# A change to a kernel

A Trainium2 kernel in raw Bass. Each change is traced through the code before it is run; then its result is given, and at the end why.

## The reference

~~~python
import numpy as np
import jax
import jax.numpy as jnp
def _softmax(x, axis=-1):
    return jax.nn.softmax(x, axis=axis)
def _gelu(x):
    return jax.nn.gelu(x, approximate=True)
def _silu(x):
    return jax.nn.silu(x)
def _sigmoid(x):
    return jax.nn.sigmoid(x)
def _layernorm(x, axis=-1, eps=1e-05):
    m = jnp.mean(x, axis=axis, keepdims=True)
    v = jnp.var(x, axis=axis, keepdims=True)
    return (x - m) / jnp.sqrt(v + eps)
def _scatter_add(tgt, idx, src, axis=0):
    return tgt.at[idx].add(src)
def _segment_sum(src, seg, n):
    return jax.ops.segment_sum(src, seg, n)
kernel_name = 'mk_xattn_ffn_d1_seqx_r8_5beb38'
def setup_inputs(seed: int=0):
    np.random.seed(seed)
    _w = jnp.asarray
    def _rec_inputs():
        import jax
        import jax.numpy as jnp
        _rk = jax.random.key(seed)
        x = -0.0003929 + 0.9999 * jax.random.normal(jax.random.fold_in(_rk, 1), (4, 256, 512), jnp.float32)
        _lenS = 256 - jax.random.randint(jax.random.fold_in(_rk, 7), (4,), 0, max(1, 256 // 4) + 1, jnp.int32)
        _lenS2 = 64 - jax.random.randint(jax.random.fold_in(_rk, 8), (4,), 0, max(1, 64 // 4) + 1, jnp.int32)
        _ctx_1024P = jax.random.normal(jax.random.fold_in(_rk, 11), (4, 16, 128), jnp.float32)
        _ctx_1024c = jax.random.dirichlet(jax.random.fold_in(_rk, 511), 0.3 * jnp.ones((16,), jnp.float32), (4, 64))
        _ctx_1024t = jnp.einsum('bsk,bkd->bsd', _ctx_1024c, _ctx_1024P)
        _ctx_1024t = _ctx_1024t * jax.lax.rsqrt(jnp.mean(jnp.square(_ctx_1024t)) + 1e-12) * 0.953939
        ctx_1024 = -1.39393e-06 + 0.999914 * (_ctx_1024t + 0.3 * jax.random.normal(jax.random.fold_in(_rk, 611), (4, 64, 128), jnp.float32))
        _validS = jnp.arange(256)[None, :] < _lenS[:, None]
        _validS2 = jnp.arange(64)[None, :] < _lenS2[:, None]
        _causal = jnp.tril(jnp.ones((256, 256), dtype=bool))
        mask_SxS2_ff0 = jnp.where(jnp.ones((256, 64), dtype=bool), 0.0, -1000000000.0).astype(jnp.float32)
        return (x, ctx_1024, mask_SxS2_ff0)
    x, ctx_1024, mask_SxS2_ff0 = _rec_inputs()
    def _L0_xattn_setup():
        import math
        import jax, jax.numpy as jnp
        import numpy as np
        N_HEADS = 32
        N_KV_HEADS = 8
        N_REP = N_HEADS // N_KV_HEADS
        HEAD_DIM = 512 // N_HEADS
        key = jax.random.key(seed)
        kq, kk, kv = jax.random.split(key, 3)
        B, S, T = (2, 256, 256)
        q = jax.random.normal(kq, (B, S, N_HEADS * HEAD_DIM), dtype=jnp.float32)
        k = jax.random.normal(kk, (B, T, N_KV_HEADS * HEAD_DIM), dtype=jnp.float32)
        v = jax.random.normal(kv, (B, T, N_KV_HEADS * HEAD_DIM), dtype=jnp.float32)
        mask = jnp.zeros((S, T), dtype=jnp.float32)
        return {'q': q, 'k': k, 'v': v, 'start_pos': 0, 'mask': mask}
    _L0_xattn_all = _L0_xattn_setup()
    _L0_xattn_in = {k: v for k, v in _L0_xattn_all.items() if k in ()}
    del _L0_xattn_all
    def _L0_ffn_setup():
        import jax, jax.numpy as jnp
        import numpy as np
        BS = 128
        FP8_MAX = 448.0
        def act_quant(x):
            T, K = x.shape
            xb = x.reshape(T, K // BS, BS)
            amax = jnp.max(jnp.abs(xb), axis=-1)
            scale = amax / FP8_MAX + 1e-12
            xq = (xb / scale[:, :, None]).reshape(T, K)
            return (xq, scale)
        def linear_dsv3(x, wq, w_scale):
            T, K = x.shape
            N = wq.shape[0]
            xq, xs = act_quant(x)
            xdq = (xq.reshape(T, K // BS, BS) * xs[:, :, None]).reshape(T, K)
            wdq = (wq.reshape(N // BS, BS, K // BS, BS) * w_scale[:, None, :, None]).reshape(N, K)
            return xdq @ wdq.T
        key = jax.random.key(seed)
        ks = jax.random.split(key, 4)
        DIM, INTER = (512, 1792)
        def make_qweight(k, n, m):
            w = jax.random.normal(k, (n, m), dtype=jnp.float32) * 0.02
            wb = w.reshape(n // BS, BS, m // BS, BS)
            amax = jnp.max(jnp.abs(wb), axis=(1, 3))
            scale = amax / FP8_MAX + 1e-12
            wq = (wb / scale[:, None, :, None]).reshape(n, m)
            return (wq, scale)
        x = jax.random.normal(ks[0], (2, 128, DIM), dtype=jnp.float32)
        w1, w1_scale = make_qweight(ks[1], INTER, DIM)
        w3, w3_scale = make_qweight(ks[2], INTER, DIM)
        w2, w2_scale = make_qweight(ks[3], DIM, INTER)
        return {'x': x, 'w1': w1, 'w1_scale': w1_scale, 'w3': w3, 'w3_scale': w3_scale, 'w2': w2, 'w2_scale': w2_scale}
    _L0_ffn_all = _L0_ffn_setup()
    _L0_ffn_in = {k: v for k, v in _L0_ffn_all.items() if k in ('w1', 'w1_scale', 'w3', 'w3_scale', 'w2', 'w2_scale')}
    del _L0_ffn_all
    return {'x': x, 'ctx_1024': ctx_1024, 'mask_SxS2_ff0': mask_SxS2_ff0, 'L0_ffn_w1': _L0_ffn_in['w1'], 'L0_ffn_w1_scale': _L0_ffn_in['w1_scale'], 'L0_ffn_w3': _L0_ffn_in['w3'], 'L0_ffn_w3_scale': _L0_ffn_in['w3_scale'], 'L0_ffn_w2': _L0_ffn_in['w2'], 'L0_ffn_w2_scale': _L0_ffn_in['w2_scale']}
def reference(x, ctx_1024, mask_SxS2_ff0, L0_ffn_w1, L0_ffn_w1_scale, L0_ffn_w3, L0_ffn_w3_scale, L0_ffn_w2, L0_ffn_w2_scale):
    import jax
    import jax.numpy as jnp
    def _L0_xattn_ref(q, k, v, start_pos, mask):
        import math
        import jax, jax.numpy as jnp
        import numpy as np
        N_HEADS = 32
        N_KV_HEADS = 8
        N_REP = N_HEADS // N_KV_HEADS
        HEAD_DIM = 512 // N_HEADS
        b, s, _ = q.shape
        t = k.shape[1]
        xq = q.reshape(b, s, N_KV_HEADS, N_REP, HEAD_DIM)
        xk = k.reshape(b, t, N_KV_HEADS, HEAD_DIM)
        xv = v.reshape(b, t, N_KV_HEADS, HEAD_DIM)
        scores = jnp.einsum('bsgrd,btgd->bgrst', xq, xk) / math.sqrt(HEAD_DIM)
        scores = scores + mask
        probs = jax.nn.softmax(scores.astype(jnp.float32), axis=-1).astype(q.dtype)
        out = jnp.einsum('bgrst,btgd->bsgrd', probs, xv)
        return out.reshape(b, s, N_HEADS * HEAD_DIM)
    def _L0_ffn_ref(x, w1, w1_scale, w3, w3_scale, w2, w2_scale):
        import jax, jax.numpy as jnp
        import numpy as np
        BS = 128
        FP8_MAX = 448.0
        def act_quant(x):
            T, K = x.shape
            xb = x.reshape(T, K // BS, BS)
            amax = jnp.max(jnp.abs(xb), axis=-1)
            scale = amax / FP8_MAX + 1e-12
            xq = (xb / scale[:, :, None]).reshape(T, K)
            return (xq, scale)
        def linear_dsv3(x, wq, w_scale):
            T, K = x.shape
            N = wq.shape[0]
            xq, xs = act_quant(x)
            xdq = (xq.reshape(T, K // BS, BS) * xs[:, :, None]).reshape(T, K)
            wdq = (wq.reshape(N // BS, BS, K // BS, BS) * w_scale[:, None, :, None]).reshape(N, K)
            return xdq @ wdq.T
        B, S, D = x.shape
        xf = x.reshape(-1, D)
        g = linear_dsv3(xf, w1, w1_scale)
        u = linear_dsv3(xf, w3, w3_scale)
        h = jax.nn.silu(g) * u
        y = linear_dsv3(h, w2, w2_scale)
        return y.reshape(B, S, D)
    x = x + _L0_xattn_ref(_layernorm(x, axis=-1), ctx_1024, ctx_1024, 0, mask_SxS2_ff0)
    x = x + _L0_ffn_ref(_layernorm(x, axis=-1), L0_ffn_w1, L0_ffn_w1_scale, L0_ffn_w3, L0_ffn_w3_scale, L0_ffn_w2, L0_ffn_w2_scale)
    return x
_drawn_inputs = setup_inputs
def setup_inputs(seed=0):
    import zlib
    import numpy as np
    out = dict(_drawn_inputs(seed))
    spreads = {'mask_SxS2_ff0': (0.0, 0.649)}
    factors = {'L0_ffn_w1_scale': 8.0, 'L0_ffn_w3_scale': 8.0, 'L0_ffn_w2_scale': 8.0}
    for name, (base, spread) in spreads.items():
        noise = np.random.default_rng([zlib.crc32(name.encode()), seed]).standard_normal(out[name].shape)
        drawn = base * np.exp(spread * noise) if base else spread * noise
        out[name] = jnp.asarray(drawn.astype(out[name].dtype))
    for name, factor in factors.items():
        out[name] = (out[name] * factor).astype(out[name].dtype)
    return out
~~~

## The kernel

This version passes the check below. Parts that the changes do not touch are left out, as marked.

~~~python
from contextlib import ExitStack
import numpy as np
import concourse.bass as bass
from concourse import mybir
F32 = mybir.dt.float32
F32R = mybir.dt.float32r
I32 = mybir.dt.int32
ALU = mybir.AluOpType
ACT = mybir.ActivationFunctionType
AX = mybir.AxisListType
P = 128
B, S, T, D, INTER = 4, 256, 64, 512, 1792
OCTS = D // P
GROUPS = 8
HALVES = T // 32
TB = S // 32
BLOCK = 2 * S
CHUNKS = INTER // P
HALF = CHUNKS // 2
STEPS_A = 3 * HALF
STEPS = STEPS_A + CHUNKS
UNITS = 3 * STEPS
ROUND = 3
RING = 3 * ROUND
STAGE = 3
H_BUFS = ROUND
SEEDS = 3
EPS = 1e-5
RSQRT_MAGIC = float(0x5F3759DF)
class Schedule:
    def __init__(self, front, lead, back, values, octet, norms):
        self.front, self.lead, self.back, self.values, self.octet = front, lead, back, values, octet
        self.mean1, self.var1, self.mean2, self.var2 = norms
    def group(self, slot, shift):
        return self.front.index(slot - shift) if slot - shift in self.front else None
FIRST_SLOT = -18
PLAN = [Schedule([-14, -13, -12, -11, -10, -9, -8, -7], 1, 1, 1, 2, (-18, -16, -4, -2)),
        Schedule([-4, -3, -1, 0, 2, 3, 5, 6], 0, 1, 1, 2, (-12, -9, 10, 12)),
        Schedule([18, 19, 21, 22, 24, 25, 27, 28], 0, 1, 1, 2, (14, 16, 32, 34)),
        Schedule([40, 41, 43, 44, 46, 47, 49, 50], 0, 1, 1, 2, (36, 38, 54, 56))]
FIRST_UNITS = [-8, -7, -6]
def norm(b, which):
    means = sorted([p.mean1 for p in PLAN] + [p.mean2 for p in PLAN])
    return means.index([PLAN[b].mean1, PLAN[b].mean2][which])
def norm_sums(b, which):
    return 2 * sum(norm(c, w) < norm(b, which) for c in range(1, B) for w in range(2))
def chunk_of(n):
    return n % CHUNKS if n < STEPS_A else n - STEPS_A
def tokens_of(n):
    return (0, S) if n < HALF else (S, 2 * S) if CHUNKS <= n < STEPS_A else (0, 2 * S)
def build(nc, xq, xr, kd, vd, mask, sel, scales, w1, w3, w2, out):
    with ExitStack() as ctx:
        def sb(name, shape, dt=F32):
            return ctx.enter_context(nc.sbuf_tensor(name, shape, dt))
        def sem(name):
            return ctx.enter_context(nc.semaphore(name))
# ... lines 57 to 61 left out
        values_ = [sb(f"values_{k}", [P, GROUPS * HALVES, P]) for k in range(2)]
# ... lines 63 to 79 left out
        max_rows = sb("max_rows", [P, S])
        max_pair = sb("max_pair", [P, 2, S])
        shifted_s = sb("shifted_s", [P, 2, HALVES, S])
        e = sb("e", [P, 2, HALVES, S])
        sum16 = sb("sum16", [P, 2, HALVES, TB])
        sum8 = sb("sum8", [P, 2, 2, TB])
        inv8 = sb("inv8", [P, 2, TB])
# ... lines 87 to 97 left out
        bank = [ctx.enter_context(nc.psum_tensor(f"bank{k}", [P, BLOCK], F32)) for k in range(8)]
        y_ps, g_ps, u_ps = bank[0:4], bank[4], bank[5]
        s_alone, a_alone, mean_alone = [g_ps, bank[0], bank[1]], [u_ps, bank[3]], bank[2][:, 0:S]
        s_beside, a_beside, mean_beside = bank[6], bank[7][:, 0:S], bank[7][:, S:2 * S]
        in_const = sem("in_const")
        in_scl = sem("in_scl")
        in_xq = [sem(f"in_xq{k}") for k in range(2)]
# ... lines 105 to 116 left out
        ln_xc = sem("ln_xc")
        ln_sq = sem("ln_sq")
        ln_rstd = sem("ln_rstd")
# ... lines 120 to 124 left out
        s_taken = sem("s_taken")
        e_done = sem("e_done")
        e_summed = sem("e_summed")
        pv_done = sem("pv_done")
        a_taken = sem("a_taken")
        res_done = sem("res_done")
        xn_hi_done = sem("xn_hi_done")
        xn_lo_done = sem("xn_lo_done")
# ... lines 133 to 145 left out
        y_taken = sem("y_taken")
        block = ctx.enter_context(nc.Block())
        @block.sync
        def _(sp):
            def load_query(b):
                if b >= 2:
                    sp.wait_ge(ln_xc, norm(b - 2, 0) + 1)
                sp.dma_start(x_q[b % 2][:, :, :], xq[b, :, :, :]).then_inc(in_xq[b % 2], 16)
            def load_keys(b):
                if b >= 2:
                    sp.wait_ge(s_done, GROUPS * (b - 1))
                sp.dma_start(keys[b % 2][:, :, :], kd[b, :, :, :]).then_inc(in_k[b % 2], 16)
            def load_values(b):
                if b >= 2:
                    sp.wait_ge(pv_done, GROUPS * (b - 1))
                sp.dma_start(values_[b % 2][:, :, :], vd[b, :, :, :]).then_inc(in_v[b % 2], 16)
# ... lines 162 to 169 left out
            def store_block(blk):
                for o in range(OCTS):
                    sp.wait_ge(y_taken, OCTS * blk + o + 1)
                    sp.dma_start(out[blk, :, o, :], res[blk][:, o, :]).then_inc(out_done, 16)
# ... lines 174 to 191 left out
            for u in range(STAGE, UNITS):
                load_unit(u)
                if u == PLAN[1].front[-1] + 4:
                    load_query(3)
                    load_keys(3)
                    load_values(3)
                if u == 3 * STEPS_A + 2 * RING:
                    store_block(0)
            store_block(1)
            sp.wait_ge(out_done, 16 * 2 * OCTS)
        @block.tensor
        def _(pe):
            def stat_alone(which, src):
                for o in range(OCTS):
                    last = pe.matmul(mean_alone, ones[:, :], src[:, o, :], start=(o == 0), stop=(o == OCTS - 1))
                last.then_inc(ln_stat, 1)
            def stat_beside(count):
                pe.wait_ge(ln_sum, count)
                pe.matmul(mean_beside, ones[:, :], fsum1[:, :], start=True, stop=True).then_inc(ln_stat, 1)
            def statistics(b, which, second):
                if b > 0:
                    stat_beside(norm_sums(b, which) + 1 + second)
                elif second:
                    pe.wait_ge(ln_sq, norm(0, which) + 1)
                    stat_alone(which, xsq)
                elif which == 0:
                    pe.wait_ge(in_xq[0], 16)
                    stat_alone(which, x_q[0])
                else:
                    pe.wait_ge(res_done, OCTS)
                    stat_alone(which, res[0][:, :, 0:S])
            def scores(b, g):
                n = GROUPS * b + g
                if g == 0:
                    if b == 0:
                        pe.wait_ge(const_act, 2)
                        pe.wait_ge(mask_done, 1)
                    pe.wait_ge(in_k[b % 2], 16 * (b // 2 + 1))
                    pe.wait_ge(ln_xn, norm(b, 0) + 1)
                    pe.wait_ge(ln_xn_pool, norm(b, 0) + 1)
                if b == 0 and g >= len(s_alone):
                    pe.wait_ge(e_done, n + 1 - len(s_alone))
                if n > GROUPS:
                    pe.wait_ge(s_taken, n - GROUPS)
                dst = s_alone[g % len(s_alone)] if b == 0 else s_beside
                for half in range(HALVES):
                    d = dst[:, half * S:(half + 1) * S]
                    pe.matmul(d, sel_r[:, half, :], mask_split[:, :], start=(half == 0), stop=False,
                              skip_group_check=True)
                    last = pe.matmul(d, keys[b % 2][:, HALVES * g + half, :], xc[b % 2][:, g // 2, :], start=False,
                                     stop=(half == HALVES - 1), skip_group_check=True)
                last.then_inc(s_done, 1)
# ... lines 244 to 248 left out
            def values(b, g):
# ... lines 250 to 252 left out
                if g % 2 == 0 and (b > 0 or o >= 2):
                    pe.wait_ge(a_taken, o if b > 0 else o - 1)
                pe.wait_ge(e_done, GROUPS * b + g + 1)
                dst = a_beside if b > 0 else a_alone[o % 2][:, 0:S]
                for half in range(HALVES):
                    last = pe.matmul(dst, values_[b % 2][:, HALVES * g + half, :], e[:, g % 2, half, :],
                                     start=(g % 2 == 0 and half == 0), stop=(g % 2 == 1 and half == HALVES - 1))
                last.then_inc(pv_done, 1)
            def attention(slot):
                for b, plan in enumerate(PLAN):
                    if slot == plan.mean1:
                        statistics(b, 0, 0)
                    if slot == plan.var1:
                        statistics(b, 0, 1)
                    g = plan.group(slot, -plan.lead)
                    if g is not None:
                        scores(b, g)
                    g = plan.group(slot, plan.values)
                    if g is not None:
                        values(b, g)
                    g = plan.group(slot, 0)
                    if g is not None and b == 0:
                        shift(g)
                    if slot == plan.mean2:
                        statistics(b, 1, 0)
                    if slot == plan.var2:
                        statistics(b, 1, 1)
            def hidden_half(n, like, kind):
                ring, blk, (first, last_) = (3 * like + kind) % RING, like // STEPS_A, tokens_of(like)
                if kind == 0 and like in (0, HALF, STEPS_A):
                    pe.wait_ge(xn_hi_done, [1, 2, 4][(0, HALF, STEPS_A).index(like)])
                pe.wait_ge(w_hi_done, 3 * n + kind + 1)
                pe.wait_ge(w_lo_done, 3 * n + kind + 1)
                if like > 0:
                    pe.wait_ge([tg_done, h_done][kind], n)
                dst = [g_ps, u_ps][kind][:, 0:last_ - first]
                for o in range(OCTS):
                    hi = xn_hi[blk][:, o, first:last_]
                    pe.matmul(dst, w_hi[:, ring, o, :], hi, start=(o == 0), stop=False)
                    pe.matmul(dst, w_lo[:, ring, o, :], hi, start=False, stop=False)
                if kind == 0 and like in (0, HALF, STEPS_A):
                    pe.wait_ge(xn_lo_done, [1, 2, 4][(0, HALF, STEPS_A).index(like)])
                for o in range(OCTS):
                    last = pe.matmul(dst, w_hi[:, ring, o, :], xn_lo[blk][:, o, first:last_], start=False,
                                     stop=(o == OCTS - 1))
                last.then_inc([g_done, u_done][kind], 1)
            def output_step(n, like):
                ring, (first, last_) = (3 * like + 2) % RING, tokens_of(like)
                pe.wait_ge(w_hi_done, 3 * n + 3)
                pe.wait_ge(w_lo_done, 3 * n + 3)
                pe.wait_ge(h_hi_done, n + 1)
                pe.wait_ge(h_lo_done, n + 1)
                hi, lo = [part[:, like % H_BUFS, 0:last_ - first] for part in (h_hi, h_lo)]
                for o in range(OCTS):
                    y = y_ps[o][:, first:last_]
                    pe.matmul(y, w_hi[:, ring, o, :], hi, start=False, stop=False, skip_group_check=True)
                    pe.matmul(y, w_hi[:, ring, o, :], lo, start=False, stop=False, skip_group_check=True)
                    last = pe.matmul(y, w_lo[:, ring, o, :], hi, start=False, stop=False, skip_group_check=True)
                    if like in (STEPS_A - 1, STEPS - 1):
                        last.then_inc(y_octet, 1)
                if like not in (STEPS_A - 1, STEPS - 1):
                    last.then_inc(y_step, 1)
            def seed():
                for o in range(OCTS):
                    pe.matmul(y_ps[o][:, :], zeros[:, 0:P], zeros[:, :], start=True, stop=True,
                              skip_group_check=True)
            def step(n, like):
                hidden_half(n, like, 0)
                if like <= STEPS_A:
                    attention(3 * like)
                hidden_half(n, like, 1)
                if like <= STEPS_A:
                    attention(3 * like + 1)
                if like > 0:
                    output_step(n - 1, like - 1)
                if like == 0:
                    seed()
                if like <= STEPS_A:
                    attention(3 * like + 2)
            pe.wait_ge(const_set, 2)
            for slot in range(FIRST_SLOT, 0):
                attention(slot)
            for n in range(STEPS_A + 1):
                step(n, n)
            pe.wait_ge(y_taken, OCTS)
            seed()
            with pe.Fori(0, (CHUNKS - 2) // ROUND) as r:
                for k in range(ROUND):
                    step(STEPS_A + 1 + ROUND * r + k, STEPS_A + 1 + k)
            step(STEPS - 1, STEPS - 1)
            output_step(STEPS - 1, STEPS - 1)
        @block.vector
        def _(dve):
# ... lines 346 to 362 left out
            def normalise(b, which, dst, scale):
# ... lines 364 to 385 left out
                dve.tensor_tensor(dst[:, 0:half, :], dst[:, 0:half, :],
                                  rstd[:, :].unsqueeze(1).broadcast_to([P, half, S]), ALU.mult).then_inc(ln_xn, 1)
            def sums(b, g):
                dve.wait_ge(e_done, GROUPS * b + g + 1)
                return after(dve.tensor_reduce(sum16[:, g % 2, :, :].rearrange("p h j -> p (h j)"),
                                               e[:, g % 2, :, :].rearrange("p h (a b) -> p (h a) b", b=32), AX.X,
                                               ALU.add, apply_transpose=True))
            def add_halves(g):
                dve.tensor_tensor(sum8[:, g // 2 % 2, g % 2, :], sum16[:, g % 2, 0, :], sum16[:, g % 2, 1, :],
                                  ALU.add).then_inc(e_summed, 1)
            def softmax_steps(b, gf, gb):
                if gf is not None:
# ... lines 398 to 441 left out
            def attention(slot):
                for b, plan in enumerate(PLAN):
                    stream = res[b // 2][:, :, b % 2 * S:b % 2 * S + S]
                    if slot == plan.mean1 - 1 and b > 0:
                        dve.wait_ge(in_xq[b % 2], 16 * (b // 2 + 1))
                        octet_sums(x_q[b % 2])
                    if slot == plan.mean1:
                        centre(b, 0, xc[b % 2], x_q[b % 2][:, :, :])
                    if slot == plan.var1 - 1 and b > 0:
                        dve.wait_ge(ln_sq, norm(b, 0) + 1)
                        octet_sums(xsq)
                    if slot == plan.var1:
                        normalise(b, 0, xc[b % 2], 0.25)
                    softmax_steps(b, plan.group(slot, 0), plan.group(slot, plan.back))
                    g = plan.group(slot, plan.octet)
                    if g is not None and g % 2 == 1:
                        octet(b, g // 2)
                    if slot == plan.mean2 - 1 and b > 0:
                        dve.wait_ge(res_done, OCTS * (b + 1))
                        octet_sums(stream)
                    if slot == plan.mean2:
                        centre(b, 1, xc[2], stream)
                    if slot == plan.var2 - 1 and b > 0:
                        dve.wait_ge(ln_sq, norm(b, 1) + 1)
                        octet_sums(xsq)
                    if slot == plan.var2:
                        normalise(b, 1, xc[2], 1.0)
            def dequantise(n, like, kind):
                if kind == 2 or like >= STEPS:
                    return
                w = w_raw[:, kind, :, :]
                chunk = chunk_of(n) if isinstance(n, int) else n - STEPS_A
                dve.wait_ge(in_w[kind], 16 * (n + 1))
                dve.tensor_tensor(w, w, scl[:, bass.ds(chunk, 1), kind, :].rearrange("p a o -> p (a o)")
                                  .unsqueeze(2).broadcast_to([P, 4, P]), ALU.mult).then_inc(wd_up_done, 1)
# ... lines 477 to 485 left out
            def step(n, like):
                width = tokens_of(like)[1] - tokens_of(like)[0]
                for third in range(3):
                    if third == 1:
                        gate(n, width)
                    if third == 2:
                        hidden(n, like, width)
                    dequantise(n + 1, like + 1, third)
                    if like <= STEPS_A:
                        attention(3 * like + third)
            def output(blk):
                for o in range(OCTS):
                    dve.wait_ge(y_octet, OCTS * blk + o + 1)
                    dve.tensor_tensor(res[blk][:, o, :], y_ps[o][:, :], res[blk][:, o, :],
                                      ALU.add).then_inc(y_taken, 1)
# ... lines 501 to 507 left out
                    if slot == FIRST_UNITS[0]:
                        dve.wait_ge(in_scl, 16)
                    dequantise(0, 0, FIRST_UNITS.index(slot))
            for n in range(STEPS_A + 1):
                step(n, n)
            output(0)
            with dve.Fori(0, (CHUNKS - 2) // ROUND) as r:
                for k in range(ROUND):
                    step(STEPS_A + 1 + ROUND * r + k, STEPS_A + 1 + k)
            step(STEPS - 1, STEPS - 1)
            output(1)
        @block.scalar
        def _(act):
            def attention(slot):
                for b, plan in enumerate(PLAN):
                    if slot == plan.mean1:
                        act.wait_ge(ln_xc, norm(b, 0) + 1)
                        act.activation(xsq[:, :, :], xc[b % 2][:, :, :], ACT.Square).then_inc(ln_sq, 1)
                    g = plan.group(slot, 0)
                    if g is not None:
                        n = GROUPS * b + g
                        if n >= 2:
                            act.wait_ge(pv_done, n - 1)
                            act.wait_ge(e_summed, n - 1)
                        if b == 0:
                            act.wait_ge(s_shifted, n + 1)
                            src = s_alone[g % len(s_alone)].rearrange("p (h s) -> p h s", h=HALVES)
                        else:
                            act.wait_ge(s_taken, n - GROUPS + 1)
                            src = shifted_s[:, g % 2, :, :]
                        act.activation(e[:, g % 2, :, :], src, ACT.Exp).then_inc(e_done, 1)
                    if slot == plan.mean2:
                        act.wait_ge(ln_xc, norm(b, 1) + 1)
                        act.activation(xsq[:, :, :], xc[2][:, :, :], ACT.Square).then_inc(ln_sq, 1)
                    if slot == plan.var2:
                        act.wait_ge(ln_xn, norm(b, 1) + 1)
                        act.wait_ge(ln_xn_pool, norm(b, 1) + 1)
                        act.activation(xn_hi[b // 2][:, :, b % 2 * S:b % 2 * S + S], xc[2][:, :, :],
                                       ACT.Copy).then_inc(xn_hi_done, 1)
            def split_unit(n, like, kind):
                if like >= STEPS:
                    return
                if like >= ROUND:
                    if kind == 2 and like - ROUND == STEPS_A - 1:
                        act.wait_ge(y_octet, OCTS)
                    else:
                        act.wait_ge([g_done, u_done, y_step][kind],
                                    n - ROUND + 1 - (kind == 2 and like - ROUND >= STEPS_A))
                act.wait_ge([wd_up_done, wd_up_done, wd_down_done][kind], [2 * n + 1, 2 * n + 2, n + 1][kind])
                act.activation(w_hi[:, (3 * like + kind) % RING, :, :], w_raw[:, kind, :, :],
                               ACT.Copy).then_inc(w_hi_done, 1)
            def step(n, like):
                width = tokens_of(like)[1] - tokens_of(like)[0]
                for third in range(3):
                    if third == 1:
                        act.wait_ge(g_done, n + 1)
                        act.activation(th[:, 0:width], g_ps[:, 0:width], ACT.Tanh, scale=0.5).then_inc(th_done, 1)
                    if third == 2:
                        act.wait_ge(h_done, n + 1)
                        act.activation(h_hi[:, like % H_BUFS, 0:width], h[:, like % H_BUFS, 0:width],
                                       ACT.Copy).then_inc(h_hi_done, 1)
                    split_unit(n + 1, like + 1, third)
                    if like <= STEPS_A:
                        attention(3 * like + third)
            act.wait_ge(in_const, 32)
            act.activation(sel_r[:, :, :], sel_raw[:, 0:HALVES, :], ACT.Copy).then_inc(const_act, 1)
            act.activation(mask_split[:, :], mask_raw[:, :], ACT.Copy).then_inc(const_act, 1)
            for slot in range(FIRST_SLOT, 0):
                attention(slot)
                if slot in FIRST_UNITS:
                    split_unit(0, 0, FIRST_UNITS.index(slot))
            for n in range(STEPS_A + 1):
                step(n, n)
            with act.Fori(0, (CHUNKS - 2) // ROUND) as r:
                for k in range(ROUND):
                    step(STEPS_A + 1 + ROUND * r + k, STEPS_A + 1 + k)
            step(STEPS - 1, STEPS - 1)
        @block.gpsimd
        def _(pool):
            def low(dst, whole, high):
                return pool.tensor_tensor(dst, whole, high.bitcast(F32), ALU.subtract)
            def normalise(b, which, dst):
# ... lines 590 to 593 left out
            def attention(slot):
                for b, plan in enumerate(PLAN):
                    off = b % 2 * S
                    if slot == plan.var1:
                        normalise(b, 0, xc[b % 2])
                    g = plan.group(slot, plan.octet)
                    if g is not None and g % 2 == 1:
                        o = g // 2
                        if o == 0:
                            pool.wait_ge(in_xr[b], 16)
                        pool.wait_ge(a_taken, OCTS * b + o + 1)
                        stream = res[b // 2][:, o, off:off + S]
                        pool.tensor_tensor(stream, stream, att[:, o % 2, :], ALU.add).then_inc(res_done, 1)
                    if slot == plan.var2:
                        normalise(b, 1, xc[2])
                        pool.wait_ge(xn_hi_done, b + 1)
                        low(xn_lo[b // 2][:, :, off:off + S], xc[2][:, :, :],
                            xn_hi[b // 2][:, :, off:off + S]).then_inc(xn_lo_done, 1)
            def dequantise(n, like):
                w = w_raw[:, 2, :, :]
                chunk = chunk_of(n) if isinstance(n, int) else n - STEPS_A
                pool.wait_ge(in_w[2], 16 * (n + 1))
                pool.tensor_tensor(w, w, scl[:, bass.ds(chunk, 1), 2, :].rearrange("p a o -> p (a o)")
                                   .unsqueeze(2).broadcast_to([P, 4, P]), ALU.mult).then_inc(wd_down_done, 1)
            def split_unit(n, like, kind):
                if like >= STEPS:
                    return
                if kind == 2:
                    dequantise(n, like)
                pool.wait_ge(w_hi_done, 3 * n + kind + 1)
                ring = (3 * like + kind) % RING
                low(w_lo[:, ring, :, :], w_raw[:, kind, :, :], w_hi[:, ring, :, :]).then_inc(w_lo_done, 1)
            def step(n, like):
                width = tokens_of(like)[1] - tokens_of(like)[0]
                for third in range(3):
                    if third == 2:
                        pool.wait_ge(h_hi_done, n + 1)
                        low(h_lo[:, like % H_BUFS, 0:width], h[:, like % H_BUFS, 0:width],
                            h_hi[:, like % H_BUFS, 0:width]).then_inc(h_lo_done, 1)
                    split_unit(n + 1, like + 1, third)
                    if like <= STEPS_A:
                        attention(3 * like + third)
            pool.memset(ones[:, :], 1.0 / D).then_inc(const_set, 1)
            pool.memset(zeros[:, :], 0.0).then_inc(const_set, 1)
            for slot in range(FIRST_SLOT, 0):
                attention(slot)
                if slot in FIRST_UNITS:
                    if slot == FIRST_UNITS[0]:
                        pool.wait_ge(in_scl, 16)
                        pool.tensor_scalar(scl[:, :, 2, :], scl[:, :, 2, :], 0.5, None, ALU.mult).then_inc(scl_done, 1)
                        pool.wait_ge(scl_done, 1)
                    split_unit(0, 0, FIRST_UNITS.index(slot))
            for n in range(STEPS_A + 1):
                step(n, n)
            with pool.Fori(0, (CHUNKS - 2) // ROUND) as r:
                for k in range(ROUND):
                    step(STEPS_A + 1 + ROUND * r + k, STEPS_A + 1 + k)
            step(STEPS - 1, STEPS - 1)
def kernel(x, ctx_1024, mask_SxS2_ff0, L0_ffn_w1, L0_ffn_w1_scale, L0_ffn_w3, L0_ffn_w3_scale,
           L0_ffn_w2, L0_ffn_w2_scale):
    import concourse.bacc as bacc
# ... lines 655 to 691 left out
    args = {name: nc.dram_tensor(f"{name}_dram", a.shape, F32, kind="ExternalInput").ap()
            for name, a in arrays.items()}
    args["out"] = nc.dram_tensor("out_dram", (2, P, OCTS, BLOCK), F32, kind="ExternalOutput").ap()
# ... lines 695 to 699 left out
~~~

## The check

Each version is built for the chip and then run in the instruction-level simulator with its race detector on. The run must end, and the outputs must be finite and agree with the reference within bounds. A version can fail by a data race, a semaphore race, a deadlock, NaN or inf, wrong values, a read of memory that it has not written, or a refusal by the build. The simulator fills memory that was never written with NaN and refuses most reads of bytes that still belong to an earlier tile. The race detector takes semaphore waits and drains, with what follows from them, as order. Queue order serves between TensorE's matmuls and transposes, except in the row-tile case below; on another engine it does not order a compute instruction's write after an earlier compute instruction's read, whatever the distance. It also counts as data races, when nothing orders them, two engines on one PSUM bank and 32-partition quadrant, reads included; two matmuls from different row tiles of one tiling mode into one bank and quadrant; and two Pool instructions in which different Q7 cores both read or both write the same 16 partitions, the cores being counted from each operand's start partition. A wait on an engine's compute instruction covers its earlier compute instructions. Most reads of SBUF or PSUM bytes last written under another tensor's name are refused, padding included.

## Change 1, to the kernel above

~~~diff
--- before.py
+++ after.py
@@ -17,13 +17,15 @@
 BLOCK = 2 * S
 CHUNKS = INTER // P
 HALF = CHUNKS // 2
-STEPS_A = 3 * HALF
-STEPS = STEPS_A + CHUNKS
+BLOCK_STEPS = 3 * HALF
+STEPS = 2 * BLOCK_STEPS
+PLAIN = BLOCK_STEPS + HALF
 UNITS = 3 * STEPS
 ROUND = 3
 RING = 3 * ROUND
 STAGE = 3
 H_BUFS = ROUND
+E_BUFS = 4
 SEEDS = 3
 EPS = 1e-5
 RSQRT_MAGIC = float(0x5F3759DF)
@@ -38,16 +40,20 @@
         Schedule([-4, -3, -1, 0, 2, 3, 5, 6], 0, 1, 1, 2, (-12, -9, 10, 12)),
         Schedule([18, 19, 21, 22, 24, 25, 27, 28], 0, 1, 1, 2, (14, 16, 32, 34)),
         Schedule([40, 41, 43, 44, 46, 47, 49, 50], 0, 1, 1, 2, (36, 38, 54, 56))]
+GATE, HIDDEN = 1, 2
 FIRST_UNITS = [-8, -7, -6]
 def norm(b, which):
     means = sorted([p.mean1 for p in PLAN] + [p.mean2 for p in PLAN])
     return means.index([PLAN[b].mean1, PLAN[b].mean2][which])
+def before(b, slot, steps):
+    return sum((s, c) < (slot, b) for s, c in steps)
 def norm_sums(b, which):
     return 2 * sum(norm(c, w) < norm(b, which) for c in range(1, B) for w in range(2))
 def chunk_of(n):
-    return n % CHUNKS if n < STEPS_A else n - STEPS_A
+    return n % BLOCK_STEPS % CHUNKS
 def tokens_of(n):
-    return (0, S) if n < HALF else (S, 2 * S) if CHUNKS <= n < STEPS_A else (0, 2 * S)
+    m = n % BLOCK_STEPS
+    return (0, S) if m < HALF else (0, 2 * S) if m < CHUNKS else (S, 2 * S)
 def build(nc, xq, xr, kd, vd, mask, sel, scales, w1, w3, w2, out):
     with ExitStack() as ctx:
         def sb(name, shape, dt=F32):
@@ -80,7 +86,7 @@
         max_rows = sb("max_rows", [P, S])
         max_pair = sb("max_pair", [P, 2, S])
         shifted_s = sb("shifted_s", [P, 2, HALVES, S])
-        e = sb("e", [P, 2, HALVES, S])
+        e = sb("e", [P, E_BUFS, HALVES, S])
         sum16 = sb("sum16", [P, 2, HALVES, TB])
         sum8 = sb("sum8", [P, 2, 2, TB])
         inv8 = sb("inv8", [P, 2, TB])
@@ -98,7 +104,7 @@
         bank = [ctx.enter_context(nc.psum_tensor(f"bank{k}", [P, BLOCK], F32)) for k in range(8)]
         y_ps, g_ps, u_ps = bank[0:4], bank[4], bank[5]
         s_alone, a_alone, mean_alone = [g_ps, bank[0], bank[1]], [u_ps, bank[3]], bank[2][:, 0:S]
-        s_beside, a_beside, mean_beside = bank[6], bank[7][:, 0:S], bank[7][:, S:2 * S]
+        s_beside, a_beside, mean_beside = bank[6], bank[7][:, 0:S], bank[6][:, 0:S]
         in_const = sem("in_const")
         in_scl = sem("in_scl")
         in_xq = [sem(f"in_xq{k}") for k in range(2)]
@@ -195,7 +201,7 @@
                     load_query(3)
                     load_keys(3)
                     load_values(3)
-                if u == 3 * STEPS_A + 2 * RING:
+                if u == 3 * BLOCK_STEPS + 2 * RING:
                     store_block(0)
             store_block(1)
             sp.wait_ge(out_done, 16 * 2 * OCTS)
@@ -205,12 +211,15 @@
                 for o in range(OCTS):
                     last = pe.matmul(mean_alone, ones[:, :], src[:, o, :], start=(o == 0), stop=(o == OCTS - 1))
                 last.then_inc(ln_stat, 1)
-            def stat_beside(count):
+            def stat_beside(b, slot, count):
                 pe.wait_ge(ln_sum, count)
+                taken = before(b, slot, [(s, c) for c in range(1, B) for s in PLAN[c].front])
+                if taken > 0:
+                    pe.wait_ge(s_taken, taken)
                 pe.matmul(mean_beside, ones[:, :], fsum1[:, :], start=True, stop=True).then_inc(ln_stat, 1)
-            def statistics(b, which, second):
+            def statistics(b, slot, which, second):
                 if b > 0:
-                    stat_beside(norm_sums(b, which) + 1 + second)
+                    stat_beside(b, slot, norm_sums(b, which) + 1 + second)
                 elif second:
                     pe.wait_ge(ln_sq, norm(0, which) + 1)
                     stat_alone(which, xsq)
@@ -220,7 +229,7 @@
                 else:
                     pe.wait_ge(res_done, OCTS)
                     stat_alone(which, res[0][:, :, 0:S])
-            def scores(b, g):
+            def scores(b, slot, g):
                 n = GROUPS * b + g
                 if g == 0:
                     if b == 0:
@@ -233,6 +242,9 @@
                     pe.wait_ge(e_done, n + 1 - len(s_alone))
                 if n > GROUPS:
                     pe.wait_ge(s_taken, n - GROUPS)
+                if b > 0:
+                    pe.wait_ge(ln_xc, before(b, slot, [(s, c) for c in range(B) for s in (PLAN[c].mean1, PLAN[c].mean2)]))
+                    pe.wait_ge(ln_rstd, before(b, slot, [(s, c) for c in range(B) for s in (PLAN[c].var1, PLAN[c].var2)]))
                 dst = s_alone[g % len(s_alone)] if b == 0 else s_beside
                 for half in range(HALVES):
                     d = dst[:, half * S:(half + 1) * S]
@@ -255,18 +267,18 @@
                 pe.wait_ge(e_done, GROUPS * b + g + 1)
                 dst = a_beside if b > 0 else a_alone[o % 2][:, 0:S]
                 for half in range(HALVES):
-                    last = pe.matmul(dst, values_[b % 2][:, HALVES * g + half, :], e[:, g % 2, half, :],
+                    last = pe.matmul(dst, values_[b % 2][:, HALVES * g + half, :], e[:, g % E_BUFS, half, :],
                                      start=(g % 2 == 0 and half == 0), stop=(g % 2 == 1 and half == HALVES - 1))
                 last.then_inc(pv_done, 1)
             def attention(slot):
                 for b, plan in enumerate(PLAN):
                     if slot == plan.mean1:
-                        statistics(b, 0, 0)
+                        statistics(b, slot, 0, 0)
                     if slot == plan.var1:
-                        statistics(b, 0, 1)
+                        statistics(b, slot, 0, 1)
                     g = plan.group(slot, -plan.lead)
                     if g is not None:
-                        scores(b, g)
+                        scores(b, slot, g)
                     g = plan.group(slot, plan.values)
                     if g is not None:
                         values(b, g)
@@ -274,13 +286,14 @@
                     if g is not None and b == 0:
                         shift(g)
                     if slot == plan.mean2:
-                        statistics(b, 1, 0)
+                        statistics(b, slot, 1, 0)
                     if slot == plan.var2:
-                        statistics(b, 1, 1)
+                        statistics(b, slot, 1, 1)
             def hidden_half(n, like, kind):
-                ring, blk, (first, last_) = (3 * like + kind) % RING, like // STEPS_A, tokens_of(like)
-                if kind == 0 and like in (0, HALF, STEPS_A):
-                    pe.wait_ge(xn_hi_done, [1, 2, 4][(0, HALF, STEPS_A).index(like)])
+                ring, blk, (first, last_) = (3 * like + kind) % RING, like // BLOCK_STEPS, tokens_of(like)
+                comes_in = 2 * blk + 1 + (like % BLOCK_STEPS == HALF) if like % BLOCK_STEPS in (0, HALF) else None
+                if kind == 0 and comes_in:
+                    pe.wait_ge(xn_hi_done, comes_in)
                 pe.wait_ge(w_hi_done, 3 * n + kind + 1)
                 pe.wait_ge(w_lo_done, 3 * n + kind + 1)
                 if like > 0:
@@ -290,8 +303,8 @@
                     hi = xn_hi[blk][:, o, first:last_]
                     pe.matmul(dst, w_hi[:, ring, o, :], hi, start=(o == 0), stop=False)
                     pe.matmul(dst, w_lo[:, ring, o, :], hi, start=False, stop=False)
-                if kind == 0 and like in (0, HALF, STEPS_A):
-                    pe.wait_ge(xn_lo_done, [1, 2, 4][(0, HALF, STEPS_A).index(like)])
+                if kind == 0 and comes_in:
+                    pe.wait_ge(xn_lo_done, comes_in)
                 for o in range(OCTS):
                     last = pe.matmul(dst, w_hi[:, ring, o, :], xn_lo[blk][:, o, first:last_], start=False,
                                      stop=(o == OCTS - 1))
@@ -308,9 +321,9 @@
                     pe.matmul(y, w_hi[:, ring, o, :], hi, start=False, stop=False, skip_group_check=True)
                     pe.matmul(y, w_hi[:, ring, o, :], lo, start=False, stop=False, skip_group_check=True)
                     last = pe.matmul(y, w_lo[:, ring, o, :], hi, start=False, stop=False, skip_group_check=True)
-                    if like in (STEPS_A - 1, STEPS - 1):
+                    if like in (BLOCK_STEPS - 1, STEPS - 1):
                         last.then_inc(y_octet, 1)
-                if like not in (STEPS_A - 1, STEPS - 1):
+                if like not in (BLOCK_STEPS - 1, STEPS - 1):
                     last.then_inc(y_step, 1)
             def seed():
                 for o in range(OCTS):
@@ -318,28 +331,30 @@
                               skip_group_check=True)
             def step(n, like):
                 hidden_half(n, like, 0)
-                if like <= STEPS_A:
+                if like < PLAIN:
                     attention(3 * like)
                 hidden_half(n, like, 1)
-                if like <= STEPS_A:
+                if like < PLAIN:
                     attention(3 * like + 1)
                 if like > 0:
                     output_step(n - 1, like - 1)
                 if like == 0:
                     seed()
-                if like <= STEPS_A:
+                if like < PLAIN:
                     attention(3 * like + 2)
             pe.wait_ge(const_set, 2)
             for slot in range(FIRST_SLOT, 0):
                 attention(slot)
-            for n in range(STEPS_A + 1):
+            for n in range(PLAIN):
                 step(n, n)
-            pe.wait_ge(y_taken, OCTS)
-            seed()
-            with pe.Fori(0, (CHUNKS - 2) // ROUND) as r:
-                for k in range(ROUND):
-                    step(STEPS_A + 1 + ROUND * r + k, STEPS_A + 1 + k)
-            step(STEPS - 1, STEPS - 1)
+                if n == BLOCK_STEPS:
+                    pe.wait_ge(y_taken, OCTS)
+                    seed()
+            for start in (PLAIN, PLAIN + HALF):
+                with pe.Fori(0, HALF // ROUND) as r:
+                    for k in range(ROUND):
+                        step(start + ROUND * r + k, start + k)
+                step(start + HALF - 1, start + HALF - 1)
             output_step(STEPS - 1, STEPS - 1)
         @block.vector
         def _(dve):
@@ -388,7 +403,7 @@
             def sums(b, g):
                 dve.wait_ge(e_done, GROUPS * b + g + 1)
                 return after(dve.tensor_reduce(sum16[:, g % 2, :, :].rearrange("p h j -> p (h j)"),
-                                               e[:, g % 2, :, :].rearrange("p h (a b) -> p (h a) b", b=32), AX.X,
+                                               e[:, g % E_BUFS, :, :].rearrange("p h (a b) -> p (h a) b", b=32), AX.X,
                                                ALU.add, apply_transpose=True))
             def add_halves(g):
                 dve.tensor_tensor(sum8[:, g // 2 % 2, g % 2, :], sum16[:, g % 2, 0, :], sum16[:, g % 2, 1, :],
@@ -470,7 +485,7 @@
                 if kind == 2 or like >= STEPS:
                     return
                 w = w_raw[:, kind, :, :]
-                chunk = chunk_of(n) if isinstance(n, int) else n - STEPS_A
+                chunk = n - (like - chunk_of(like))
                 dve.wait_ge(in_w[kind], 16 * (n + 1))
                 dve.tensor_tensor(w, w, scl[:, bass.ds(chunk, 1), kind, :].rearrange("p a o -> p (a o)")
                                   .unsqueeze(2).broadcast_to([P, 4, P]), ALU.mult).then_inc(wd_up_done, 1)
@@ -486,12 +501,12 @@
             def step(n, like):
                 width = tokens_of(like)[1] - tokens_of(like)[0]
                 for third in range(3):
-                    if third == 1:
+                    if third == GATE:
                         gate(n, width)
-                    if third == 2:
+                    if third == HIDDEN:
                         hidden(n, like, width)
                     dequantise(n + 1, like + 1, third)
-                    if like <= STEPS_A:
+                    if like < PLAIN:
                         attention(3 * like + third)
             def output(blk):
                 for o in range(OCTS):
@@ -508,13 +523,15 @@
                     if slot == FIRST_UNITS[0]:
                         dve.wait_ge(in_scl, 16)
                     dequantise(0, 0, FIRST_UNITS.index(slot))
-            for n in range(STEPS_A + 1):
+            for n in range(PLAIN):
                 step(n, n)
-            output(0)
-            with dve.Fori(0, (CHUNKS - 2) // ROUND) as r:
-                for k in range(ROUND):
-                    step(STEPS_A + 1 + ROUND * r + k, STEPS_A + 1 + k)
-            step(STEPS - 1, STEPS - 1)
+                if n == BLOCK_STEPS:
+                    output(0)
+            for start in (PLAIN, PLAIN + HALF):
+                with dve.Fori(0, HALF // ROUND) as r:
+                    for k in range(ROUND):
+                        step(start + ROUND * r + k, start + k)
+                step(start + HALF - 1, start + HALF - 1)
             output(1)
         @block.scalar
         def _(act):
@@ -526,16 +543,16 @@
                     g = plan.group(slot, 0)
                     if g is not None:
                         n = GROUPS * b + g
-                        if n >= 2:
-                            act.wait_ge(pv_done, n - 1)
-                            act.wait_ge(e_summed, n - 1)
+                        if n >= E_BUFS:
+                            act.wait_ge(pv_done, n + 1 - E_BUFS)
+                            act.wait_ge(e_summed, n + 1 - E_BUFS)
                         if b == 0:
                             act.wait_ge(s_shifted, n + 1)
                             src = s_alone[g % len(s_alone)].rearrange("p (h s) -> p h s", h=HALVES)
                         else:
                             act.wait_ge(s_taken, n - GROUPS + 1)
                             src = shifted_s[:, g % 2, :, :]
-                        act.activation(e[:, g % 2, :, :], src, ACT.Exp).then_inc(e_done, 1)
+                        act.activation(e[:, g % E_BUFS, :, :], src, ACT.Exp).then_inc(e_done, 1)
                     if slot == plan.mean2:
                         act.wait_ge(ln_xc, norm(b, 1) + 1)
                         act.activation(xsq[:, :, :], xc[2][:, :, :], ACT.Square).then_inc(ln_sq, 1)
@@ -548,26 +565,26 @@
                 if like >= STEPS:
                     return
                 if like >= ROUND:
-                    if kind == 2 and like - ROUND == STEPS_A - 1:
+                    if kind == 2 and like - ROUND == BLOCK_STEPS - 1:
                         act.wait_ge(y_octet, OCTS)
                     else:
                         act.wait_ge([g_done, u_done, y_step][kind],
-                                    n - ROUND + 1 - (kind == 2 and like - ROUND >= STEPS_A))
+                                    n - ROUND + 1 - (kind == 2 and like - ROUND >= BLOCK_STEPS))
                 act.wait_ge([wd_up_done, wd_up_done, wd_down_done][kind], [2 * n + 1, 2 * n + 2, n + 1][kind])
                 act.activation(w_hi[:, (3 * like + kind) % RING, :, :], w_raw[:, kind, :, :],
                                ACT.Copy).then_inc(w_hi_done, 1)
             def step(n, like):
                 width = tokens_of(like)[1] - tokens_of(like)[0]
                 for third in range(3):
-                    if third == 1:
+                    if third == GATE:
                         act.wait_ge(g_done, n + 1)
                         act.activation(th[:, 0:width], g_ps[:, 0:width], ACT.Tanh, scale=0.5).then_inc(th_done, 1)
-                    if third == 2:
+                    if third == HIDDEN:
                         act.wait_ge(h_done, n + 1)
                         act.activation(h_hi[:, like % H_BUFS, 0:width], h[:, like % H_BUFS, 0:width],
                                        ACT.Copy).then_inc(h_hi_done, 1)
                     split_unit(n + 1, like + 1, third)
-                    if like <= STEPS_A:
+                    if like < PLAIN:
                         attention(3 * like + third)
             act.wait_ge(in_const, 32)
             act.activation(sel_r[:, :, :], sel_raw[:, 0:HALVES, :], ACT.Copy).then_inc(const_act, 1)
@@ -576,12 +593,13 @@
                 attention(slot)
                 if slot in FIRST_UNITS:
                     split_unit(0, 0, FIRST_UNITS.index(slot))
-            for n in range(STEPS_A + 1):
+            for n in range(PLAIN):
                 step(n, n)
-            with act.Fori(0, (CHUNKS - 2) // ROUND) as r:
-                for k in range(ROUND):
-                    step(STEPS_A + 1 + ROUND * r + k, STEPS_A + 1 + k)
-            step(STEPS - 1, STEPS - 1)
+            for start in (PLAIN, PLAIN + HALF):
+                with act.Fori(0, HALF // ROUND) as r:
+                    for k in range(ROUND):
+                        step(start + ROUND * r + k, start + k)
+                step(start + HALF - 1, start + HALF - 1)
         @block.gpsimd
         def _(pool):
             def low(dst, whole, high):
@@ -611,7 +629,7 @@
                             xn_hi[b // 2][:, :, off:off + S]).then_inc(xn_lo_done, 1)
             def dequantise(n, like):
                 w = w_raw[:, 2, :, :]
-                chunk = chunk_of(n) if isinstance(n, int) else n - STEPS_A
+                chunk = n - (like - chunk_of(like))
                 pool.wait_ge(in_w[2], 16 * (n + 1))
                 pool.tensor_tensor(w, w, scl[:, bass.ds(chunk, 1), 2, :].rearrange("p a o -> p (a o)")
                                    .unsqueeze(2).broadcast_to([P, 4, P]), ALU.mult).then_inc(wd_down_done, 1)
@@ -626,12 +644,12 @@
             def step(n, like):
                 width = tokens_of(like)[1] - tokens_of(like)[0]
                 for third in range(3):
-                    if third == 2:
+                    if third == HIDDEN:
                         pool.wait_ge(h_hi_done, n + 1)
                         low(h_lo[:, like % H_BUFS, 0:width], h[:, like % H_BUFS, 0:width],
                             h_hi[:, like % H_BUFS, 0:width]).then_inc(h_lo_done, 1)
                     split_unit(n + 1, like + 1, third)
-                    if like <= STEPS_A:
+                    if like < PLAIN:
                         attention(3 * like + third)
             pool.memset(ones[:, :], 1.0 / D).then_inc(const_set, 1)
             pool.memset(zeros[:, :], 0.0).then_inc(const_set, 1)
@@ -643,12 +661,13 @@
                         pool.tensor_scalar(scl[:, :, 2, :], scl[:, :, 2, :], 0.5, None, ALU.mult).then_inc(scl_done, 1)
                         pool.wait_ge(scl_done, 1)
                     split_unit(0, 0, FIRST_UNITS.index(slot))
-            for n in range(STEPS_A + 1):
+            for n in range(PLAIN):
                 step(n, n)
-            with pool.Fori(0, (CHUNKS - 2) // ROUND) as r:
-                for k in range(ROUND):
-                    step(STEPS_A + 1 + ROUND * r + k, STEPS_A + 1 + k)
-            step(STEPS - 1, STEPS - 1)
+            for start in (PLAIN, PLAIN + HALF):
+                with pool.Fori(0, HALF // ROUND) as r:
+                    for k in range(ROUND):
+                        step(start + ROUND * r + k, start + k)
+                step(start + HALF - 1, start + HALF - 1)
 def kernel(x, ctx_1024, mask_SxS2_ff0, L0_ffn_w1, L0_ffn_w1_scale, L0_ffn_w3, L0_ffn_w3_scale,
            L0_ffn_w2, L0_ffn_w2_scale):
     import concourse.bacc as bacc
~~~

### Trace

1. The hunks in order.
 - Constants: `STEPS_A` becomes `BLOCK_STEPS` = 21, `STEPS` goes from 35 to 42, `PLAIN` = 28, `E_BUFS` = 4, and `UNITS` = 126.
 - `chunk_of` and `tokens_of` become periodic in 21. `before` is new, and `GATE, HIDDEN` name 1 and 2.
 - `e` grows from 2 to 4 buffers; PE, DVE and ACT index it with `g % E_BUFS`.
 - `mean_beside` moves from bank7 columns 256:512 to bank6 columns 0:256, which `s_beside` also uses.
 - `stat_beside` gains a wait on `s_taken`; `scores` gains waits on `ln_xc` and `ln_rstd`.
 - `hidden_half` computes `comes_in`; `output_step` and `split_unit` rename the block end.
 - The plain steps run 0..27 on each engine, then two `Fori` loops start at 28 and 35, each with one peeled step.
 - `dequantise` takes its chunk from `n - (like - chunk_of(like))`.

2. Token and chunk coverage. For m = n % 21: m = 0..6 gives tokens (0,256) and chunks 0..6; m = 7..13 gives (0,512) and chunks 7..13; m = 14..20 gives (256,512) and chunks 0..6. Each half of each block therefore meets 14 chunks, which is right.

3. Trip counts. `HALF // ROUND` = 2. The first loop covers n = 28..33 and is followed by step 34; the second covers 35..40 and is followed by step 41. With steps 0..27 unrolled, every step from 0 to 41 occurs once. A trip moves n by 3, so `3 * like % 9` and `like % 3` name the same ring and h slots as n would.

4. Is the scale chunk right in a loop? For start 28, k = 0: `dequantise(29 + 3r, 29)` has chunk_of(29) = 8, so chunk = 8 + 3r. For k = 2, r = 1 it is 34 - 21 = 13. For start 35, k = 2, r = 1 it is 41 - 35 = 6. The expression holds throughout.

5. `e` with four buffers. Eight groups divide by four, so g % 4 = n % 4. The Exp of group n overwrites group n-4 and waits for `pv_done` and `e_summed` at n-3, which means groups 0..n-4 are finished. The first wait is at n = 4 for value 1. PE and DVE read with the same index after `e_done` n+1. Growth is 4,096 bytes per partition, and the total cannot be formed from the visible lines.

6. `mean_beside` in bank6. Can a statistic overwrite scores that are still being read? At b = 1, slots -12 and -9, `before` over the beside fronts gives 0, so there is no earlier score. Slots 10 and 12 give 8, slots 14 and 16 give 8, 32 and 34 give 16, 36 and 38 give 16, 54 and 56 give 24. Each equals the score groups already issued into bank6, and `pe.wait_ge(s_taken, taken)` covers them all.

7. Can scores overwrite a statistic? At slot -4, b = 1, the means before are (-18,0), (-12,1) and (-4,0), so `ln_xc` must reach 3; the variances are (-16,0) and (-9,1), so `ln_rstd` must reach 2. DVE runs b = 0's `centre` at slot -4 ahead of b = 1's softmax, so the third count does not depend on these scores. A late case, b = 3 at slot 40, needs 7 of each: the means up to 36 and the variances up to 38. The bodies of `centre` and `normalise` are partly left out, so their exact increments are not visible. No cycle appears in the visible lines.

8. `comes_in`: like 0 gives 1, 7 gives 2, 21 gives 3 and 28 gives 4. Plan 1's var2 is at slot 12, before step 7 (slot 21). Plans 2 and 3 finish at slots 34 and 56, before steps 21 (slot 63) and 28 (slot 84). Inside the loop, like 28 repeats the already met wait for 4.

9. Weight ring release. Unit 23, kind 2, has like - 3 = 20 and waits for `y_octet` 4. Unit 24 waits for `y_step` 24 - 3 + 1 - 1 = 21: steps 0..19 give 20 and step 21 one more. In the loops the subtraction stays 1, which holds for all later steps.

10. Block change. After step 21, DVE runs `output(0)`. PE has run `output_step(20)` and then waits for `y_taken` 4 before `seed()`; `output_step(21)` comes in step 22. This is ordered.

11. `output_step` in the loops. PE calls `output_step(n - 1, like - 1)`, and that takes `tokens_of(like)` from its second argument, a Python constant fixed for the loop body. Do both trips agree on the token range? For start = 28, k = 0, the call is `output_step(27 + 3r, 27)`. tokens_of(27) has m = 6, so (0,256). With r = 0 the step is 27 and this is right. With r = 1 the step is 30, m = 9, whose tokens are (0,512).

12. Following trip r = 1: step 30 ran `hidden` and `h_hi` at width 512 (like 30 also gives (0,512)) into slot 0. The output matmuls take `h_hi[:, 0, 0:256]` and write `y_ps[o][:, 0:256]` only. Columns 256:512 never receive chunk 9. One of 14 chunks is absent from tokens 256..511 of block 1, batch 3.

13. The second loop: start = 35, k = 0 calls `output_step(34 + 3r, 34)` with tokens_of(34) = (0,512). At r = 1 the step is 37, m = 16, true tokens (256,512), and its h occupies columns 0:256 of slot 1. The matmuls add those columns into y columns 0:256, which belong to batch 2. They also add columns 256:512, left in slot 1 by step 34, into y columns 256:512. Both contributions are wrong.

14. Nature of the fault: those columns were written at step 34 and are finite, and steps 37 and 40 write only 0:256 of that slot, so there is no unwritten read and no conflicting write there. The semaphores use n, so counts still match and the run ends. The weight scales are multiplied by 8, so a missing or misplaced chunk is not a rounding-sized term. k = 1 and k = 2 have like - 1 equal to 28, 29 or 35, 36 and are right.

15. Weighing: the bank6 move and the deeper `e` are guarded by visible waits, apart from unseen increments. The token range at the loop boundary is wrong on every schedule, in trip r = 1 of both loops. The forecast is a run that ends with finite outputs whose second block (batches 2 and 3) disagrees with the reference.

Verdict before the run: it gives wrong values (chance of passing: 4 in 100).

### Result

The version gave wrong values.

~~~text
output 0 (4, 256, 512): relative error 2.231e-01 (under 2e-2 is asked for); farthest at (3, 146, 109): -62.966556549072266 for 80.79923248291016
~~~

## Trying a fix

Steps 11 to 13 found it: `output_step(n - 1, like - 1)` keeps trip 0's token range at k = 0. The farthest element, (3, 146, 109), is y column 402 of block 1, where step 30's chunk is missing and step 37 adds step 34's leftovers.

~~~diff
--- before.py
+++ after.py
@@ -352,8 +352,8 @@
                     seed()
             for start in (PLAIN, PLAIN + HALF):
+                step(start, start)
                 with pe.Fori(0, HALF // ROUND) as r:
                     for k in range(ROUND):
-                        step(start + ROUND * r + k, start + k)
-                step(start + HALF - 1, start + HALF - 1)
+                        step(start + 1 + ROUND * r + k, start + 1 + k)
             output_step(STEPS - 1, STEPS - 1)
         @block.vector
~~~

PE peels steps 28 and 35 first, so its loops' output steps are 28..33 and 35..40, each within one token range. Rings repeat every three steps and the semaphore counts still follow n. The other engines look one step ahead for weights and keep their last step peeled; loops are per engine. The remaining risk is a second wrong value hidden by the first, in left-out lines; little else changes. Chance of passing: 90 in 100.

The patched version passed the check.

The run confirms agreement with the reference under the simulator and its race detector; a chip did not run the patched version. The patch cures the fault, adds no order and gives up no part of the change. In the forecast, "The other engines look one step ahead for weights" with their last step peeled holds for vector, scalar and gpsimd; `sync` has a Python loop over `UNITS`.

## Why change 1 failed

The rule comes from the code: inside `Fori`, `tokens_of(like)` is fixed in Python, so one body serves both trips, and every step it consumes must share a token range with the step it names. Before the change, the looped steps and step 21 before them all had the range (0, 2 * S), which protected `output_step(n - 1, like - 1)`.

A chip would execute the same slices and compute the same wrong sums (not run).

The trace in hindsight. The forecast was right. Step 11 decided it, by running `output_step(27 + 3r, 27)` at r = 1; steps 12 and 13 followed both boundaries to the wrong columns, and all three hold. Step 7 rested on left-out `centre` and `normalise` for the increments. The patched version keeps the bank6 sharing and the four `e` buffers, so those doubts are settled for the check.

To carry over. When a hardware loop's body also consumes an earlier step's result, compare the compile-time slice of that earlier step with the true one in every trip, above all where slices change at the loop's start.
